# A change to a kernel

A Trainium2 kernel in raw Bass. Each change is traced through the code before it is run; then its result is given, and at the end why.

## The inputs

From the reference program:

~~~python
kernel_name = 'mk_xattn_ffn_d4_seqx_r4_d018c2'
~~~

The reference program's inputs, by name, type and shape:

~~~text
x: float32 [8, 256, 256]
ctx_1024: float32 [8, 256, 256]
mask_BxS2_bk0: bool [8, 256]
mask_Bx1xSxS2_bf0: bool [8, 1, 256, 256]
L0_xattn_Wk: float32 [256, 256]
L0_xattn_Wq: float32 [256, 256]
L0_xattn_Wv: float32 [256, 256]
L0_xattn_Wo: float32 [256, 256]
L0_ffn_gate_w: float32 [256, 8]
L0_ffn_w1: float32 [8, 256, 1024]
L0_ffn_b1: float32 [8, 1024]
L0_ffn_w2: float32 [8, 1024, 256]
L0_ffn_b2: float32 [8, 256]
L1_xattn_ln_x_w: float32 [256]
L1_xattn_ln_x_b: float32 [256]
L1_xattn_ln_l_w: float32 [256]
L1_xattn_ln_l_b: float32 [256]
L1_xattn_Wq: float32 [256, 512]
L1_xattn_Wkv: float32 [256, 1024]
L1_xattn_q_scale: float32 [64]
L1_xattn_k_scale: float32 [64]
L1_xattn_Wo: float32 [512, 256]
L1_xattn_ln_o_w: float32 [256]
L1_xattn_ln_o_b: float32 [256]
L1_ffn_W_in: float32 [256, 1024]
L1_ffn_b_in: float32 [1024]
L1_ffn_W_out: float32 [1024, 256]
L1_ffn_b_out: float32 [256]
L2_xattn_ln_media_w: float32 [256]
L2_xattn_ln_media_b: float32 [256]
L2_xattn_ln_lat_w: float32 [256]
L2_xattn_ln_lat_b: float32 [256]
L2_xattn_Wq: float32 [256, 512]
L2_xattn_Wk: float32 [256, 512]
L2_xattn_Wv: float32 [256, 512]
L2_xattn_Wout: float32 [512, 256]
L2_ffn_Wg: float32 [256, 8]
L2_ffn_bg: float32 [8]
L2_ffn_W1: float32 [8, 256, 512]
L2_ffn_b1: float32 [8, 512]
L2_ffn_W2: float32 [8, 512, 256]
L2_ffn_b2: float32 [8, 256]
L3_xattn_wq_w: float32 [256, 256]
L3_xattn_wq_b: float32 [256]
L3_xattn_wk_w: float32 [256, 256]
L3_xattn_wk_b: float32 [256]
L3_xattn_wv_w: float32 [256, 256]
L3_xattn_wv_b: float32 [256]
L3_xattn_wo_w: float32 [256, 256]
L3_xattn_wo_b: float32 [256]
L3_xattn_ln_g: float32 [256]
L3_xattn_ln_b: float32 [256]
L3_ffn_w1: float32 [1024, 256]
L3_ffn_b1: float32 [1024]
L3_ffn_w2: float32 [256, 1024]
L3_ffn_b2: float32 [256]
~~~

## The kernel

This version passes the check below. Parts that the changes do not touch are left out, as marked.

~~~python
import numpy as np
import concourse.bass as bass
import concourse.mybir as mybir
from contextlib import ExitStack
ACT = mybir.ActivationFunctionType
ALU = mybir.AluOpType
AX = mybir.AxisListType
F32 = mybir.dt.float32
F32R = mybir.dt.float32r
BF16 = mybir.dt.bfloat16
U8 = mybir.dt.uint8
I32 = mybir.dt.int32
# ... lines 13 to 23 left out
def _lay_rows():
    o = 0
    for name, n in (("low", 256), ("lob", 256), ("bout", 256), ("bk", 256), ("bv", 256), ("bo", 256),
                    ("lng", 256), ("lnb", 256), ("fb1", 1024), ("fb2", 256), ("bg", 8)):
# ... lines 28 to 33 left out
    def __init__(self, sem, step=1, base=0):
        self.sem, self.step, self.base = sem, step, base
    def after(self, n):
        return Flag(self.sem, self.step, self.base + n * self.step)
class Seat:
    def __init__(self, e, sem):
        self.e, self.sem, self.n, self.met = e, sem, 0, {}
    def wait_ge(self, flag, n):
        value = flag.base + n * flag.step
        if n > 0 and self.met.get(id(flag.sem), 0) < value:
            self.e.wait_ge(flag.sem, value)
            self.met[id(flag.sem)] = value
# ... lines 46 to 49 left out
    def settle(self, n=None):
        n = self.n if n is None else n
# ... lines 52 to 54 left out
    def chain(self, ins):
        self.mark(ins)
        self.settle()
# ... lines 58 to 61 left out
    def bank(self, k):
        return self.banks[self.at[k] % len(self.banks)]
# ... lines 64 to 66 left out
def region(base, own=F32):
    state = [0]
    def take(words, dt=own, **dims):
# ... lines 70 to 72 left out
        if dt is not own:
# ... lines 74 to 84 left out
class Core:
    def __init__(self, nc, io, out, ctx):
# ... lines 87 to 90 left out
        self.stat_of = {}
        sb = self.sb
        self.X = sb("X", [128, 16, 256])
# ... lines 94 to 108 left out
        self.st = sb("st", [128, 8, 6])
        self.mv = sb("mv", [128, 16, 2])
        self.mv2 = sb("mv2", [128, 16, 2])
        self.cmv = sb("cmv", [128, 16, 2])
        self.crs = sb("crs", [128, 16])
        self.rs = sb("rs", [128, 16])
# ... lines 115 to 123 left out
    def arena(self, name, words, dt=F32):
        if self.scope is None:
# ... lines 126 to 130 left out
    def flag(self, name, events=0, step=1):
        if name not in self.flags:
            self.flags[name] = Flag(self.ctx.enter_context(self.nc.semaphore(name)), step)
            self.used[name] = 0
        f = self.flags[name].after(self.used[name])
        self.used[name] += events
        return f
# ... lines 138 to 140 left out
        o, _ = COLS[name]
        return self.cols[:, o + j:o + j + 1]
    def row(self, name):
        o, n = ROWS[name]
        return self.rows[:, o:o + n]
    def bank(self, i):
        return self.banks[i][:, :]
    def stats(self, v, dst, src, t, flag=None):
        v.chain(v.e.bn_stats(self.st[:, t % 8, :], src))
        ins = v.e.bn_aggr(dst, self.st[:, t % 8, :])
        if flag is not None:
            ins.then_inc(flag.sem, 1)
    def rstd(self, g, dst, var, n, flag, eps=1e-5, op=ALU.add):
        g.chain(g.e.tensor_scalar(dst, var, eps, None, op))
        g.e.tensor_tensor(dst, dst, self.nhalf[:, 0:n], ALU.pow).then_inc(flag.sem, 1)
    def residual(self, v, t, src, heir, flag=None):
        if flag is None:
            v.chain(v.e.tensor_tensor(self.X[:, t, :], src, self.X[:, t, :], ALU.add))
        else:
            v.e.tensor_tensor(self.X[:, t, :], src, self.X[:, t, :], ALU.add).then_inc(flag[0].sem, 1)
            v.wait_ge(*flag)
        if heir:
            self.stats(v, self.mv[:, t, :], self.X[:, t, :], t, self.stat_of[heir] if t % 4 == 3 else None)
class Fence:
    def __init__(self, k, own=("pe", "dv", "ac", "po")):
# ... lines 166 to 175 left out
class Norm:
    def __init__(self, k, tag, slots, affine=None, twice=False, fresh=False, hook=None):
# ... lines 178 to 180 left out
        self.rsd = k.flag("n_rs", 4)
        self.tok = k.flag("n_tok", 4)
        self.tr = k.flag("n_tr", 8)
        self.ha = k.flag("n_ha", 4)
        self.hd = k.flag("n_hd", 4)
        k.stat_of[tag] = self.stat
# ... lines 187 to 193 left out
    def pe(self, t, behind=None):
        k = self.k
        for g in range(4):
# ... lines 197 to 199 left out
            for c in range(2):
                b = k.banks[(2 * g + c) % 4]
                if g >= 2:
                    t.wait_ge(self.ha if c == 0 else self.hd, g - 1)
                for j in range(4):
                    ins = t.e.transpose(b[:, j * 128:(j + 1) * 128], self.keep(4 * g + j)[:, c * 128:(c + 1) * 128], k.ident[:, :])
                ins.then_inc(self.tr.sem, 1)
            if behind and g:
                behind(g - 1)
        if behind:
            behind(3)
    def dv(self, v, amid=None):
        k = self.k
        for what, g in self.order():
# ... lines 214 to 216 left out
            elif what == "stat" and self.fresh:
                v.wait_ge(k.setup.x[g], 1)
                for t in T:
                    ins = v.e.bn_stats(k.st[:, t % 8, :], k.X[:, t, :])
                v.chain(ins)
                for t in T:
                    ins = v.e.bn_aggr(k.mv[:, t, :], k.st[:, t % 8, :])
                ins.then_inc(self.stat.sem, 1)
                k.setup.group_dv(v, g)
            elif what == "norm":
                v.wait_ge(self.rsd, g + 1)
                if 4 * g >= len(self.slots):
                    v.wait_ge(self.tr, 2 * (g - len(self.slots) // 4) + 2)
                    if self.hook:
                        v.settle()
                for t in T:
                    ins = v.e.tensor_scalar(self.keep(t), k.X[:, t, :], k.mv[:, t, 0:1], k.rs[:, t:t + 1], ALU.subtract, ALU.mult)
                ins.then_inc(self.tok.sem, 1)
                if amid and g == 0:
                    amid()
            elif what == "turn":
                if self.hook:
                    v.wait_ge(self.tok, g + 1)
                    for t in T:
                        self.hook(v, t, self.keep(t))
                v.wait_ge(self.tr, 2 * g + 2)
                o, i = k.HT[:, 1, g * 512:(g + 1) * 512], k.bank((2 * g + 1) % 4)
                if self.affine:
                    w, b = self.affine
                    ins = v.e.tensor_scalar(o, i, k.col(w, 1), k.col(b, 1), ALU.mult, ALU.add)
# ... lines 247 to 255 stand in the diff
            o, i = k.HT[:, 0, g * 512:(g + 1) * 512], k.bank((2 * g) % 4)
            if self.affine:
                w, b = self.affine
                ins = a.e.activation(o, i, ACT.Identity, scale=k.col(w, 0), bias=k.col(b, 0))
# ... lines 260 to 268 stand in the diff
                g.chain(g.e.tensor_scalar(dst, var, 1.0 + eps, eps * eps, ALU.mult, ALU.add))
# ... lines 270 to 275 stand in the diff
class Setup:
    def __init__(self, k):
        self.k = k
        self.idn, self.cst, self.causal = k.dma("b2", 1), k.dma("cst", 4), k.dma("mk", 1)
        self.x, self.ctx = [k.dma(f"gather{i}", 1) for i in range(4)], [k.dma(f"gather{i}", 1) for i in range(4, 8)]
        self.w0, self.rows, self.gates = k.dma("w0", 4), k.dma("rows", 1), k.dma("gw", 2)
        self.z0, self.z2 = k.dma("z0", 3), k.dma("z2", 5)
        self.made = k.flag("made", 1)
        self.tr, self.ca, self.cd = k.flag("ctx_tr", 8), k.flag("ctx_a", 4), k.flag("ctx_d", 4)
        self.cst_ = k.flag("ctx_stat", 1)
        self.crs = k.flag("ctx_rs", 1)
        self.ctx0 = k.WB[:, 0:4096].rearrange("p (t d) -> p t d", t=16)
# ... lines 288 to 291 left out
    def sp(self, s):
# ... lines 293 to 295 left out
        for g in range(4):
            s.e.dma_start(k.X[:, 4 * g:4 * g + 4, :], x[:, 4 * g:4 * g + 4, :]).then_inc(self.x[g].sem, 16)
# ... lines 298 to 303 left out
        s.e.dma_start(k.rows[:, :], io["rows"].to_broadcast([128, NROW])).then_inc(self.rows.sem, 16)
# ... lines 305 to 308 left out
        for name, blank, flag in (("sorted_h0", "blank0", self.z0), ("sorted_h2", "blank2", self.z2)):
# ... lines 310 to 313 left out
    def po(self, g):
        g.wait_ge(self.made, 1)
# ... lines 316 to 324 left out
    def group_dv(self, v, g):
        v.wait_ge(self.tr, 2 * g + 2)
        v.e.tensor_copy(self.k.ctxT[:, 1, g * 512:(g + 1) * 512], self.k.bank(4 + (2 * g + 1) % 4)).then_inc(self.cd.sem, 1)
    def stats_dv(self, v, i):
        k, T = self.k, (2 * i, 2 * i + 1)
        if i < 8:
            for t in T:
                ins = v.e.bn_stats(k.st[:, t % 8, :], self.ctx0[:, t, :])
            v.chain(ins)
            for t in T:
                ins = v.e.bn_aggr(k.cmv[:, t, :], k.st[:, t % 8, :])
# ... lines 336 to 344 left out
    def ac(self, a):
        c = self.k.io["ctx"].rearrange("(t p) d -> p t d", p=128)
        for g in range(4):
            a.e.dma_start(self.ctx0[:, 4 * g:4 * g + 4, :], c[:, 4 * g:4 * g + 4, :]).then_inc(self.ctx[g].sem, 16)
    def group_ac(self, a, g):
        a.wait_ge(self.tr, 2 * g + 1)
# ... lines 351 to 353 left out
    def group_pe(self, t, g):
        k = self.k
        t.wait_ge(self.ctx[g], 1)
        for c in range(2):
# ... lines 358 to 362 left out
            ins.then_inc(self.tr.sem, 1)
    def between(self, g):
        return (0, 1, 2) if g == 0 else (3,) if g == 1 else ()
class Layer0Attention:
    QUADS = 32
    def __init__(self, k):
# ... lines 369 to 373 left out
        self.norm = Norm(k, "l0", tiles(rb(2048, t=8, d=256)), fresh=True)
# ... lines 375 to 379 left out
        self.O = [rb(1024, q=4, n=256) for _ in range(2)]
# ... lines 381 to 388 left out
        self.opd, self.ores = f("outp", 8), f("res", 8)
# ... lines 390 to 409 left out
    def free(self, t, key):
        was = self.T.before(key)
        if was is None:
# ... lines 413 to 436 left out
    def pe_piece(self, t, kind, b, j):
        k, u = self.k, self.k.setup
        bk = k.bank(self.T.bank((kind, b, j)))
# ... lines 440 to 456 left out
        elif kind == "ot":
            t.wait_ge(self.oev, 2 * b + 2)
            for q in range(4):
                ins = t.e.transpose(bk[:, q * 128:(q + 1) * 128], self.O[b % 2][:, q, j * 128:(j + 1) * 128], k.ident[:, :])
# ... lines 461 to 505 left out
        b, c, o, _ = self.heads(n)
# ... lines 507 to 516 left out
    def values(self, t, n):
        b, _, _, heads = self.heads(n)
# ... lines 519 to 523 left out
        O = self.k.bank(4)
        for j in range(2):
            for x, h in enumerate(heads):
                ins = t.e.matmul(O[32 * x:32 * x + 32, n % 2 * 256:n % 2 * 256 + 256], self.V[b % 2][:, j, h, :],
# ... lines 528 to 534 left out
        bk = k.bank(self.T.bank((kind, b, j)))
# ... lines 536 to 549 left out
    def ac(self, a):
        k = self.k
        self.norm.ac(a)
        a.wait_ge(k.setup.cst, 4)
        for p in self.first:
            self.ac_piece(a, *p)
        for n, (mid, end) in enumerate(self.steps):
            for x in range(4):
                if n < self.QUADS:
                    u = 4 * n + x
                    P, m = self.P[u % 8], 2 * (u % 8)
                    a.wait_ge(self.maxed, u + 1)
                    for h in range(2):
                        ins = a.e.activation(P[:, h * 256:(h + 1) * 256], P[:, h * 256:(h + 1) * 256], ACT.Exp, scale=-1.0,
                                             bias=self.mx[:, m + h:m + h + 1])
                    ins.then_inc(self.exped.sem, 1)
                if x == 2:
                    for p in mid:
                        self.ac_piece(a, *p)
                for y in {1: (0, 1), 3: (3,)}.get(x, ()):
                    u = 4 * (n - 1) + y
                    if 0 <= u < 4 * self.QUADS:
                        self.turn_out(a, u)
                        a.e.activation(self.PT[y], k.bank(self.T.bank(("unit", u, 0))), ACT.Copy).then_inc(self.pt.sem, 1)
            for p in end:
                self.ac_piece(a, *p)
            if n >= 3 and n % 2:
                b, h = divmod((n - 3) // 2, 2)
                a.wait_ge(self.pved, n - 1)
                a.wait_ge(self.ott, 2 * (b - 1))
                a.e.activation(self.O[b % 2][:, 2 * h:2 * h + 2, :], k.bank(4).rearrange("p (q n) -> p q n", q=2), ACT.Copy).then_inc(self.oev.sem, 1)
        for p in self.last:
            self.ac_piece(a, *p)
    def dv_piece(self, v, kind, b, j):
        k = self.k
        bk = k.bank(self.T.bank((kind, b, j)))
# ... lines 586 to 593 left out
        elif kind == "ot":
# ... lines 595 to 599 left out
            v.e.tensor_tensor(self.On[:, j, :].rearrange("p (n d) -> p n d", d=16), o[:, :, 0:16],
                              rc.rearrange("p (n o) -> p n o", o=1).to_broadcast([128, 16, 16]), ALU.mult).then_inc(self.onrm.sem, 1)
        elif kind == "out":
            v.wait_ge(self.opd, b + 1)
            k.residual(v, 2 * b, bk[:, 0:256], "e0")
            k.residual(v, 2 * b + 1, bk[:, 256:512], "e0", (self.ores, b + 1))
# ... lines 606 to 639 left out
    def po(self, g):
        self.norm.po(g)
        self.k.setup.factors(g)
    def sp(self, s):
        pass
class Experts:
    SHIFTED, SELECTED, PLACED, KNOWN, GATED = 1, 2, 3, 4, 5
    def __init__(self, k, tag, heir, ff, topk, nt, temp, bias, nwb):
        self.k, self.tag, self.heir, self.ff, self.topk, self.nt, self.temp, self.bias, self.nwb = \
            k, tag, heir, ff, topk, nt, temp, bias, nwb
# ... lines 650 to 654 left out
        self.Hn = A[:, 10752:14880].rearrange("p (t d) -> p t d", t=16)
        self.norm = Norm(k, tag, tiles(self.Hn[:, :, 0:256]))
# ... lines 657 to 674 left out
        self.ys, self.first_gelu = [r(256) for _ in range(3)], r(1)
# ... lines 676 to 696 left out
    def pe(self, t):
# ... lines 698 to 702 left out
        bk, n = k.bank(7), self.n
# ... lines 704 to 714 left out
        for i in range(self.nt):
# ... lines 716 to 721 left out
            if self.biased(i) is not None:
# ... lines 723 to 731 left out
        k, bk = self.k, self.k.bank(7)
# ... lines 733 to 739 left out
    def turn_pe(self, t, i):
# ... lines 741 to 745 left out
        if self.biased(i) is not None:
# ... lines 747 to 767 left out
    def ac(self, a):
        k, nf, nq = self.k, self.nf, self.nq
        self.fence.pass_(a, "ac")
        self.norm.ac(a)
        a.wait_ge(self.routing, self.SHIFTED)
        a.e.activation(self.E, self.E, ACT.Exp).then_inc(self.exped.sem, 1)
        a.e.activation(self.first_gelu, k.nhalf[:, 0:1], ACT.Gelu)
        for i in range(self.nt):
            w, g = self.w[i % self.nwb], self.gb[i % 2]
            a.wait_ge(self.dn, i - 1)
            for q in range(nq):
                at = i * nq + q
                a.wait_ge(self.up_q, at + 1)
                for j in range(4):
                    ft = 4 * q + j
                    a.e.activation(g[:, ft, :], k.bank(at % 4)[:, j * 128:(j + 1) * 128], ACT.Gelu,
                                   bias=w[:, 4 * self.ff + ft:4 * self.ff + ft + 1]).then_inc(self.gel.sem, 1)
    def over(self, x):
        return x.rearrange("p (t o) -> p t o", o=1).to_broadcast([128, 16, 8])
    def select(self, v):
        k, e, L, E, M, S = self.k, v.e, self.L, self.E, self.M, self.S
        topk, m1, bc = self.topk, self.m1, self.over
        revb = k.rev[:, :].rearrange("p (o e) -> p o e", o=1).to_broadcast([128, 16, 8])
        v.wait_ge(self.logits, 1)
        lg = k.bank(7)[:, 0:128].rearrange("p (t e) -> p t e", e=8)
        if self.bias is not None:
            v.chain(e.tensor_tensor(L, lg, self.bias.rearrange("p (o e) -> p o e", o=1).to_broadcast([128, 16, 8]), ALU.add))
# ... lines 795 to 797 left out
        v.chain(e.tensor_reduce(m1, L, AX.X, ALU.max))
        e.tensor_tensor(E, L, bc(m1), ALU.subtract).then_inc(self.routing.sem, 1)
        for c in range(topk):
            if c:
                v.chain(e.tensor_scalar(S[:, 0, :, :], M[:, c - 1, :, :], -3.0e38, None, ALU.mult))
                v.chain(e.tensor_tensor(L, L, S[:, 0, :, :], ALU.add))
                v.chain(e.tensor_reduce(m1, L, AX.X, ALU.max))
            v.chain(e.tensor_tensor(M[:, c, :, :], L, bc(m1), ALU.is_equal))
            v.chain(e.tensor_tensor(M[:, c, :, :], M[:, c, :, :], revb, ALU.mult))
            v.chain(e.tensor_reduce(m1, M[:, c, :, :], AX.X, ALU.max))
            v.chain(e.tensor_tensor(M[:, c, :, :], M[:, c, :, :], bc(m1), ALU.is_equal))
    def worth(self, v):
# ... lines 810 to 812 left out
        v.chain(e.tensor_reduce(d, E, AX.X, ALU.add))
        v.chain(e.reciprocal(d, d))
        v.chain(e.tensor_tensor(E, E, bc(d), ALU.mult))
        for c in range(topk):
            v.chain(e.tensor_tensor(S[:, c, :, :], E, M[:, c, :, :], ALU.mult))
            v.chain(e.tensor_reduce(gv[:, c, :], S[:, c, :, :], AX.X, ALU.add))
# ... lines 819 to 828 left out
    def route(self, v):
# ... lines 830 to 833 left out
        bk = k.bank(7)
# ... lines 835 to 844 left out
        v.chain(e.tensor_tensor(exc, inc, tot, ALU.subtract))
        v.chain(e.tensor_tensor(exc, exc, pre, ALU.add))
        v.chain(e.tensor_scalar(nb[0], inc[:, n - 1, :], 63.5, 1.0 / 128, ALU.add, ALU.mult))
        v.chain(e.tensor_scalar(nb[0], nb[0], MAGIC, MAGIC, ALU.add, ALU.subtract))
# ... lines 849 to 856 left out
        v.chain(e.tensor_tensor(nb[0], T, nb[0], ALU.subtract))
        v.chain(e.tensor_scalar(nb[0], nb[0], 128.0, None, ALU.mult))
        v.chain(e.tensor_tensor(exc, exc, nb[0].rearrange("p (o e) -> p o e", o=1).to_broadcast([128, n, 8]), ALU.add))
        v.chain(e.tensor_tensor(exc, exc, Mf, ALU.mult))
        v.chain(e.tensor_reduce(self.posf, exc, AX.X, ALU.add))
        e.tensor_copy(self.pos, self.posf).then_inc(self.routing.sem, 1)
        v.chain(e.tensor_tensor(self.cmpb[0:1, :, :], T[0:1, :].rearrange("p (o e) -> p o e", o=1).to_broadcast([1, nt, 8]),
                                k.iota[0:1, 0:nt].rearrange("p (i o) -> p i o", o=1).to_broadcast([1, nt, 8]), ALU.is_le))
        v.chain(e.tensor_reduce(self.exf[0:1, :], self.cmpb[0:1, :, :], AX.X, ALU.add))
        e.tensor_scalar(self.ex[0:1, :], self.exf[0:1, :], 7.0, None, ALU.min).then_inc(self.routing.sem, 1)
    def dv(self, v):
# ... lines 868 to 880 left out
        for i in range(nt):
# ... lines 882 to 887 left out
            v.e.tensor_copy(self.ys[i % 3], k.bank(4 + i % 2)[:, 0:256]).then_inc(self.yc.sem, 1)
            for other in self.beside:
                other.step_dv(v, i)
    def finish(self, v, g):
# ... lines 892 to 903 left out
        ins.then_inc(k.stat_of[self.heir].sem, 1)
# ... lines 905 to 914 left out
    def po(self, g):
        k, n = self.k, self.n
        self.fence.pass_(g, "po")
        self.norm.po(g)
        g.wait_ge(self.routing, self.PLACED)
        g.wait_ge(*self.cleared)
        g.wait_ge(self.norm.tok, 4)
        for c in range(self.topk):
            g.wait_ge(self.sc, 16 * c)
            g.chain(g.e.tensor_copy(self.Hn[:, :, 256:258].bitcast(I32),
                                    k.ids[:, c, :].rearrange("p (t o) -> p t o", o=1).to_broadcast([128, 16, 2])))
            for t in range(16):
                g.e.indirect_dma_start(out=self.h, out_offset=bass.IndirectOffsetOnAxis(ap=self.pos[:, c * 16 + t:c * 16 + t + 1], axis=0),
                                       in_=self.Hn[:, t, :], in_offset=None).then_inc(self.sc.sem, 16)
        for i in range(self.nt):
            g.wait_ge(self.yc, i + 1)
            g.e.indirect_dma_start(out=self.y, out_offset=bass.IndirectOffsetOnAxis(ap=self.place[:, i:i + 1], axis=0),
                                   in_=self.ys[i % 3], in_offset=None).then_inc(self.ay[i % 3].sem, 16)
# ... lines 933 to 966 left out
class Perceiver:
    N = 128
    def __init__(self, k, which, heir, affine_x, affine_z):
        self.k, self.which, self.heir, self.affine_x = k, which, heir, affine_x
# ... lines 971 to 973 left out
        self.norm = Norm(k, f"p{which}", tiles(keep.rearrange("p (t d) -> p t d", t=8)), affine_z, twice=True)
# ... lines 975 to 998 left out
        if which == 1:
            self.sq, self.ssd, self.rn, self.nrm, self.zt = (f(n, 48) for n in ("p_sq", "p_ss", "p_rn", "p_nrm", "ztr"))
            self.ost, self.orn, self.oy, self.oa = f("ost", 8), f("orn", 8), f("oy", 8), f("oa", 8)
# ... lines 1002 to 1048 left out
    def free_m(self, t, key):
        was = self.M.before(key)
        if was is None:
# ... lines 1052 to 1061 left out
    def free_z(self, seat, key):
        was = self.Z.before(key)
        if was is None:
# ... lines 1065 to 1070 left out
    def rows_of(self, seat, b, j):
        k = self.k
        if j == 0:
            seat.wait_ge(self.cxe, b + 1)
            return self.xT[b % 2]
        self.norm.ready(seat, 2 * b)
        return k.HT[:, :, b * 256:b * 256 + 256]
    def pe_piece(self, t, kind, g, j, s):
# ... lines 1079 to 1099 left out
        elif s == 0:
# ... lines 1101 to 1106 left out
            x = self.rows_of(t, b, half)
# ... lines 1108 to 1118 left out
        elif s == 3:
            z, T, e = self.kn[self.Z.bank(key)], k.bank(5), 3 * g + j
            was = self.U.before(key)
            if was is not None:
# ... lines 1123 to 1177 left out
    def ac_piece(self, a, kind, g, j, s):
        k, key = self.k, (kind, g, j)
        if kind == "context":
            if s == 2:
                w, bias = self.affine_x
# ... lines 1183 to 1187 left out
                for c in range(2):
                    ins = a.e.activation(self.xT[g % 2][:, c, :], bk[:, c * 256:(c + 1) * 256], ACT.Identity,
                                         scale=k.col(w, c), bias=k.col(bias, c))
# ... lines 1191 to 1210 left out
    def ac(self, a):
        k = self.k
        self.fence.pass_(a, "ac")
        for p in self.early:
            self.ac_piece(a, *p)
        self.norm.ac(a)
        for p in self.first:
            self.ac_piece(a, *p)
        for i in range(0, self.N + 4, 2):
            for x in range(2):
                if i < self.N:
                    m = (i + x) % 4
                    P = self.P[m]
                    a.wait_ge(self.maxed, i + x + 1)
                    if self.which == 1:
                        ins = a.e.activation(P, P, ACT.Exp, scale=-1.0, bias=self.mx[:, m:m + 1], accum_out=self.sm[:, m:m + 1])
                    else:
                        a.wait_ge(self.turned, i + x - 3)
                        ins = a.e.activation(P, k.bank(x), ACT.Exp, bias=self.mx[:, m:m + 1], accum_out=self.sm[:, m:m + 1])
                    ins.then_inc(self.exped.sem, 1)
            for x in range(2):
                for at in (i + x, i + x + 0.5):
                    for p in self.pieces(at):
                        self.ac_piece(a, *p)
                u = i - 2 + x
                if 0 <= u < self.N:
                    _, _, h, o = self.of_unit(u)
                    a.wait_ge(self.turned, u + 1)
                    a.wait_ge(self.pved, u // 4 - 1)
                    a.e.activation(self.PT[u // 4 % 2][o][:, :, h * 128:(h + 1) * 128], k.bank(2 + u % 2).rearrange("p (k n) -> p k n", k=4),
                                   ACT.Copy).then_inc(self.pt.sem, 1)
            if i % 8 == 2 and 0 <= i - 10 < self.N:
                b, hg = divmod((i - 10) // 8, 2)
                a.wait_ge(self.pved, (i - 10) // 4 + 2)
                a.wait_ge(self.opm, b)
                a.e.activation(self.OT[:, 2 * hg:2 * hg + 2, :], k.bank(4).rearrange("p (c n) -> p c n", c=2), ACT.Copy).then_inc(self.oev.sem, 1)
    def dv_piece(self, v, kind, g, j, s):
        k, key = self.k, (kind, g, j)
        if kind == "context":
            if s == 0:
                v.wait_ge(self.ax, g + 1)
                v.wait_ge(k.setup.crs, 1)
                for i in range(2):
                    t = 2 * g + i
                    ins = v.e.tensor_scalar(self.xn[:, i, :], self.xn[:, i, :], k.cmv[:, t, 0:1], k.crs[:, t:t + 1], ALU.subtract, ALU.mult)
                ins.then_inc(self.cxn.sem, 1)
        elif kind == "out":
            if self.which == 2:
                if s == 2:
                    bk = k.bank(self.M.bank(key))
                    v.wait_ge(self.opm, g + 1)
                    k.residual(v, 2 * g, bk[:, 0:256], self.heir)
                    k.residual(v, 2 * g + 1, bk[:, 256:512], self.heir, (self.opx, g + 1))
                return
            bk = k.bank(self.M.bank(key))
            if s == 2:
                v.wait_ge(self.opm, g + 1)
                k.stats(v, k.mv2[:, 2 * g, :], bk[:, 0:256], 0)
                k.stats(v, k.mv2[:, 2 * g + 1, :], bk[:, 256:512], 1, self.ost)
            elif s == 3:
                y = self.kn[self.Z.bank(key)]
                v.wait_ge(self.ost, g + 1)
                v.wait_ge(self.orn, g + 1)
                self.free_z(v, key)
                for i in range(2):
                    t = 2 * g + i
                    ins = v.e.tensor_scalar(y[:, i * 256:(i + 1) * 256], bk[:, i * 256:(i + 1) * 256], k.mv2[:, t, 0:1], k.rs[:, t:t + 1],
                                            ALU.subtract, ALU.mult)
                ins.then_inc(self.oy.sem, 1)
            elif s == 5:
                y = self.kn[self.Z.bank(key)]
                v.wait_ge(self.oa, g + 1)
                k.residual(v, 2 * g, y[:, 0:256], self.heir)
                k.residual(v, 2 * g + 1, y[:, 256:512], self.heir, (self.opx, g + 1))
        elif j < 3:
            e = 3 * g + j
            if self.which == 1 and s == 1:
                v.wait_ge(self.sq, e + 1)
                v.wait_ge(self.nrm, e - 2)
                v.e.tensor_reduce(self.ss[e % 3], self.kn[self.Z.bank(key)].rearrange("p (h d) -> p h d", h=8), AX.X, ALU.add).then_inc(self.ssd.sem, 1)
            elif self.which == 1 and s == 2:
# ... lines 1292 to 1294 left out
                v.e.tensor_tensor(z, k.bank(self.M.bank(key)).rearrange("p (h d) -> p h d", h=8),
                                  self.ss[e % 3].rearrange("p (h o) -> p h o", o=1).to_broadcast([128, 8, 64]), ALU.mult).then_inc(self.nrm.sem, 1)
# ... lines 1297 to 1338 left out
    def largest(self, v, u):
# ... lines 1340 to 1347 left out
        else:
            v.wait_ge(self.exped, u - 3)
            v.e.tensor_reduce(self.mx[:, m:m + 1], k.bank(u % 2), AX.X, ALU.max, negate=True).then_inc(self.maxed.sem, 1)
    def po_piece(self, q, kind, g, j, s):
# ... lines 1352 to 1359 left out
        elif kind == "out" and s == 2:
            q.wait_ge(self.ost, g + 1)
            k.rstd(q, k.rs[:, 2 * g:2 * g + 2], k.mv2[:, 2 * g:2 * g + 2, 1], 2, self.orn)
        elif kind == "out" and s == 4:
            y = self.kn[self.Z.bank((kind, g, j))]
            q.wait_ge(self.oy, g + 1)
            for i in range(2):
                v = y[:, i * 256:(i + 1) * 256]
                q.chain(q.e.tensor_tensor(v, v, k.row("low"), ALU.mult))
                ins = q.e.tensor_tensor(v, v, k.row("lob"), ALU.add)
# ... lines 1370 to 1372 left out
    def mask(self, q, b):
# ... lines 1374 to 1376 left out
        q.e.tensor_scalar(self.mb[b % 2][:, 0:256], self.mk[:, b * 256:(b + 1) * 256], 1.0, BIG, ALU.subtract, ALU.mult).then_inc(self.masked.sem, 1)
    def po(self, q):
        self.fence.pass_(q, "po")
        if self.which == 1:
            q.wait_ge(self.k.setup.rows, 1)
            for b in range(2):
                ins = q.e.memset(self.mb[b][:, 256:512], 0.0)
            ins.then_inc(self.mzero.sem, 1)
            self.mask(q, 0)
        self.norm.po(q)
        if self.which == 1:
            for p in self.first:
                self.po_piece(q, *p)
            for i in range(2 * self.N + 8):
                for p in self.pieces(i / 2):
                    self.po_piece(q, *p)
            for p in self.last:
                self.po_piece(q, *p)
# ... lines 1395 to 1397 left out
    def sp_first(self, s):
        self.fence.meet(s, "sp")
        self.load_context(s, 0)
        if self.which == 1:
            s.e.dma_start(self.mk, self.k.io["mask1"].to_broadcast([128, 2048])).then_inc(self.a_mk.sem, 16)
# ... lines 1403 to 1422 left out
class Layer1Ffn(Beside):
    def __init__(self, k, heir):
        self.k, self.heir = k, heir
# ... lines 1426 to 1428 left out
        self.norm = Norm(k, "f1", tiles(r(2048, t=8, d=256)), hook=self.absmax)
# ... lines 1430 to 1441 left out
        self.dn, self.res = f("down", 16), f("res", 16)
# ... lines 1443 to 1446 left out
    def absmax(self, v, t, s):
        v.mark(v.e.tensor_reduce(self.am[:, t:t + 1], s, AX.X, ALU.max, apply_absolute_value=True))
    def pe(self, t):
# ... lines 1450 to 1474 left out
        for n in range(4):
            for j in range(4):
                i = 4 * n + j
                bk = k.bank(4 + i % 3)
                t.wait_ge(self.res, i - 2)
# ... lines 1480 to 1490 left out
    def spread_dv(self, v, dst, src, nth):
        b = self.k.bank(7)
        v.settle()
        v.e.tensor_reduce(dst, src, AX.X, ALU.max).then_inc(self.amax.sem, 1)
        v.wait_ge(self.amt, 2 * nth - 1)
        v.e.tensor_reduce(dst[0:1, :], b[0:1, 0:128], AX.X, ALU.max).then_inc(self.amr.sem, 1)
# ... lines 1497 to 1499 left out
    def step_dv(self, v, i):
        e, aw, sw, iw = v.e, self.aw, self.sw, self.iw
        if i in (0, 1):
            v.wait_ge(*self.ready_w)
            v.mark(e.tensor_reduce(aw[:, 8 * i:8 * i + 8], (self.WI, self.WO)[i], AX.X, ALU.max, apply_absolute_value=True))
# ... lines 1505 to 1510 left out
        elif 3 <= i < 19:
# ... lines 1512 to 1515 left out
            if c < 8:
                ins = e.tensor_scalar(w, w, MAGIC, None, ALU.subtract)
            else:
                ins = e.tensor_scalar(w, w, MAGIC, iw[:, c:c + 1], ALU.subtract, ALU.mult)
            if i == 18:
                ins.then_inc(self.wdone.sem, 1)
    def parts(self, v, n):
        u, hi, lo = self.xr[n % 2], self.XP[:, :, n, 0, :], self.XP[:, :, n, 1, :]
        v.chain(v.e.tensor_scalar(hi, u, MAGIC, None, ALU.subtract))
        v.e.scalar_tensor_tensor(out=lo, in0=u, scalar=MAGIC, in1=hi, op0=ALU.subtract, op1=ALU.subtract).then_inc(self.hq.sem, 1)
    def rounded(self, v, i):
        h = self.hid[i // 4][:, i % 4 * 2:i % 4 * 2 + 2, :]
        v.wait_ge(self.hrd, i + 1)
        v.e.tensor_scalar(h, h, MAGIC, self.sc[:, 5:6], ALU.subtract, ALU.mult).then_inc(self.hidq.sem, 1)
    def dv(self, v):
# ... lines 1531 to 1538 left out
        v.wait_ge(self.norm.ha, 4)
# ... lines 1540 to 1542 left out
        for n in range(4):
            for f in range(8):
# ... lines 1545 to 1548 left out
                ins = e.tensor_reduce(self.gm[:, 8 * n + f:8 * n + f + 1], self.hid[n][:, f, :], AX.X, ALU.max, apply_absolute_value=True)
# ... lines 1550 to 1557 left out
        for n in range(4):
            for j in range(4):
# ... lines 1560 to 1562 left out
                v.chain(e.tensor_tensor(k.X[:, t, :], k.X[:, t, :], k.row("bout"), ALU.add))
                v.wait_ge(self.dn, t + 1)
                k.residual(v, t, k.bank(4 + t % 3)[:, 0:256], self.heir, (self.res, t + 1))
    def ac(self, a):
        k = self.k
        self.fence.pass_(a, "ac")
        for n in range(4):
            c, q = divmod(n, 2)
            a.wait_ge(self.wturn, n + 1)
            a.e.activation(self.W1[:, c, q * 512:(q + 1) * 512], k.bank(4 + n % 2), ACT.Copy).then_inc(self.wev.sem, 1)
        self.norm.ac(a)
        a.wait_ge(self.amb, 2)
        a.wait_ge(self.norm.ha, 4)
        a.wait_ge(self.norm.hd, 4)
        for n in range(4):
            if n < 3:
                a.wait_ge(self.hq, n)
                a.e.activation(self.xr[(n + 1) % 2], k.HT[:, :, (n + 1) * 512:(n + 2) * 512], ACT.Copy,
                               scale=self.sc[:, 1:2], bias=MAGIC).then_inc(self.xrd.sem, 1)
            for f in range(8):
                at = 8 * n + f
                a.wait_ge(self.up, at + 1)
                a.e.activation(self.hid[n][:, f, :], k.bank(at % 4), ACT.Gelu, scale=self.iw[:, f:f + 1],
                               bias=k.col("bin", f)).then_inc(self.gel.sem, 1)
        a.wait_ge(self.amb, 4)
        for i in range(16):
            h = self.hid[i // 4][:, i % 4 * 2:i % 4 * 2 + 2, :]
            a.e.activation(h, h, ACT.Copy, scale=self.sc[:, 4:5], bias=MAGIC).then_inc(self.hrd.sem, 1)
    def po(self, g):
        self.fence.pass_(g, "po")
        self.norm.po(g)
class Layer3Attention(Beside):
    def __init__(self, k, heir):
        self.k, self.heir = k, heir
        r = region(k.arena("x3a", 14336))
        self.Hn = r(4096, t=16, d=256)
        self.norm = Norm(k, "x3", tiles(self.Hn))
        self.a_m = k.dma("mask0", 1)
        self.pen = k.small[:, 0:16]
# ... lines 1602 to 1608 stand in the diff
        self.am, self.ad, self.cm, self.ca = f("x3_am", 8), f("x3_ad", 8), f("x3_cm", 8), f("x3_ca", 8)
        self.om, self.od, self.st, self.rn = f("outp", 8), f("x3_od", 8), f("ost", 8), f("orn", 8)
        self.yn, self.ya, self.res = f("oy", 8), f("oa", 8), f("res", 8)
        self.penned = f("x3_pen", 1)
        self.fence = Fence(k)
        walk = []
        for i in range(10):
            for what, b in (("Q", i), ("C", i - 1), ("O", i - 2)):
                if 0 <= b < 8:
                    walk.append((what, b))
        self.R = Turns((4, 5, 6, 7, 0, 1, 2, 3), walk)
        k.leave()
# ... lines 1621 to 1626 left out
    def free(self, t, key):
        was = self.R.before(key)
        if was is not None:
            what, b = was
            t.wait_ge({"Q": self.qb, "C": self.ca, "O": self.od}[what], b + 1)
# ... lines 1632 to 1634 left out
        for h, w, flag, was in ((0, self.wk, self.km, self.kb), (1, self.wv, self.vm, self.vb)):
# ... lines 1636 to 1661 left out
    def keys_dv(self, v, b):
        k = self.k
        for h, dst, bias, done, flag in ((0, self.Ks, "bk", self.km, self.kb), (1, self.Vs, "bv", self.vm, self.vb)):
# ... lines 1665 to 1667 left out
            v.e.tensor_tensor(dst[b % 2], bk.rearrange("p (a n) -> p a n", a=2),
                              k.row(bias).rearrange("p (o n) -> p o n", o=1).to_broadcast([128, 2, 256]), ALU.add).then_inc(flag.sem, 1)
# ... lines 1670 to 1672 left out
    def amid_dv(self, v, n):
        k, b = self.k, n
        if b < 8:
            v.wait_ge(self.am, b + 1)
            v.e.tensor_tensor(self.As[b].rearrange("p (c n) -> p c n", c=2), k.bank(6)[:, 0:256].rearrange("p (c n) -> p c n", c=2),
                              k.blk[:, :].rearrange("p (o n) -> p o n", o=1).to_broadcast([128, 2, 128]), ALU.mult).then_inc(self.ad.sem, 1)
        if b + 2 < 8:
            self.keys_dv(v, b + 2)
    def step_dv(self, v, i):
        if i == 0:
            v.wait_ge(self.a_m, 1)
            v.mark(v.e.tensor_reduce(self.pen, self.mk, AX.X, ALU.max))
        elif i == 1:
            v.settle()
            v.e.tensor_scalar(self.pen, self.pen, -3.0e38, 3.0e38, ALU.mult, ALU.mult).then_inc(self.penned.sem, 1)
    def pe(self, t):
# ... lines 1689 to 1692 left out
        for i in range(10):
            if i == 2:
                self.norm.ready(t, 15)
            if i < 8:
                lo = i * 256
                bk = k.bank(self.R.bank(("Q", i)))
# ... lines 1699 to 1706 left out
            if 0 <= b < 8:
                bk = k.bank(self.R.bank(("C", b)))
# ... lines 1709 to 1713 left out
                                     start=True, stop=True)
                ins.then_inc(self.cm.sem, 1)
            b = i - 2
            if 0 <= b < 8:
                bk = k.bank(self.R.bank(("O", b)))
                self.free(t, ("O", b))
                t.wait_ge(self.ca, b + 1)
                for a in range(2):
                    for c in range(2):
                        ins = t.e.matmul(bk[:, a * 256:(a + 1) * 256], self.Cs[b % 2][:, c, a * 128:(a + 1) * 128], self.wo[:, c, :],
                                         start=c == 0, stop=c == 1)
                ins.then_inc(self.om.sem, 1)
# ... lines 1726 to 1732 stand in the diff
                a.wait_ge(self.qm, i + 1)
                a.wait_ge(self.cm, i - 2)
                for c in range(2):
                    ins = a.e.activation(self.Qs[i % 3][:, c, :], bk[:, c * 256:(c + 1) * 256], ACT.Identity, bias=k.col("bq", c))
                ins.then_inc(self.qb.sem, 1)
            b = i - 1
            if 0 <= b < 8:
                a.wait_ge(self.cm, b + 1)
                a.wait_ge(self.om, b - 1)
                a.e.activation(self.Cs[b % 2], k.bank(self.R.bank(("C", b))).rearrange("p (c n) -> p c n", c=2), ACT.Copy).then_inc(self.ca.sem, 1)
    def dv(self, v):
        k = self.k
        self.fence.pass_(v, "dv")
        self.norm.dv(v)
# ... lines 1747 to 1791 stand in the diff
                k.rstd(g, k.rs[:, 2 * i:2 * i + 2], k.mv2[:, 2 * i:2 * i + 2, 1], 2, self.rn)
            b = i - 1
# ... lines 1794 to 1805 stand in the diff
    SEGS = 25
    def __init__(self, k):
        self.k = k
        r = region(k.arena("f3a", 10240))
        rb = region(k.WB)
        wq = region(k.WA[:, 6144:8192])
        self.wq = [wq(1024, dt=BF16, k=2, n=1024), wq(1024, dt=BF16, k=8, n=256)]
        self.sc = k.small[:, 560:568]
        self.hs = [rb(1024) for _ in range(4)]
        self.scr = [[rb(256) for _ in range(2)], [rb(1024) for _ in range(2)]]
        self.hb = [r(512, dt=BF16) for _ in range(3)]
        self.hT = [r(512, dt=BF16, k=8, n=128) for _ in range(3)]
# ... lines 1818 to 1820 left out
        self.ys = [r(256) for _ in range(3)]
        self.stt = k.small[:, 128:384].rearrange("p (t s) -> p t s", t=16)
        k.stat_of["f3"] = self.stat = k.flag("n_stat", 4)
        self.rn = k.flag("n_rs", 4)
# ... lines 1825 to 1829 left out
        q = ("sqr", "top", "rsd", "cut", "mul", "inv", "rnd", "out", "tr", "ev")
        self.q = [{a: f(f"f3_{a}{j}", n) for a in q} for j in range(2)]
        self.dn, self.yd, self.res = f("down", n), f("y", n), f("f3_res", n)
# ... lines 1833 to 1860 left out
    def step_dv(self, v, i):
        e, sc = v.e, self.sc
        if i in (2, 3):
            v.wait_ge(*self.ready_w)
            j = i - 2
            e.tensor_reduce(sc[:, 4 * j:4 * j + 1], self.w[j].rearrange("p k n -> p (k n)"), AX.X, ALU.add,
# ... lines 1867 to 1871 left out
        elif 8 <= i < 14:
# ... lines 1873 to 1877 left out
            elif s == 1:
                v.mark(e.tensor_scalar(w, w, MAGIC, 1.0, ALU.subtract, ALU.min))
            else:
                e.tensor_scalar(self.wq[j], w, -1.0, None, ALU.max).then_inc(self.wready.sem, 1)
    def pe(self, t):
        k = self.k
        self.fence.pass_(t, "pe")
        for i, s in self.walk():
            if s in (8, 20):
                j = 0 if s == 8 else 1
                d = (self.xb, self.hb)[j][i % 3]
                T = k.bank(self.T.bank((i, j))).bitcast(BF16)
                was = self.T.before((i, j))
                if was is not None:
# ... lines 1892 to 1895 left out
                ins.then_inc(self.q[j]["tr"].sem, 1)
# ... lines 1897 to 1913 left out
    def ac(self, a):
        k = self.k
        self.fence.pass_(a, "ac")
        for i, s in self.walk():
            j = 0 if s < 11 else 1
            q, c = self.q[j], self.stt[:, i, 8 * j:8 * j + 4]
            src = self.xs[i % 4] if j == 0 else self.hs[i % 4]
            if s in (1, 13):
                a.wait_ge(self.xn if j == 0 else self.gel, i + 1)
                a.wait_ge(q["sqr"], i - 1)
                a.e.activation(self.scr[j][i % 2], src, ACT.Square, accum_out=c[:, 0:1]).then_inc(q["sqr"].sem, 1)
            elif s in (3, 15):
                a.wait_ge(q["rsd"], i + 1)
                a.wait_ge(q["top"], i + 1)
                a.e.activation(src, src, ACT.Copy, scale=c[:, 0:1]).then_inc(q["mul"].sem, 1)
            elif s in (7, 19):
                a.wait_ge(q["rnd"], i + 1)
                a.wait_ge(q["tr"], i - 2)
                a.e.activation((self.xb, self.hb)[j][i % 3], src, ACT.Copy, bias=-MAGIC).then_inc(q["out"].sem, 1)
            elif s in (9, 21):
                T = k.bank(self.T.bank((i, j))).bitcast(BF16)
                a.wait_ge(q["tr"], i + 1)
                a.wait_ge(self.up if j == 0 else self.dn, i - 2)
                if j == 0:
                    ins = a.e.activation(self.xT[i % 3], T[:, 0:256].rearrange("p (k n) -> p k n", k=2), ACT.Copy)
                else:
                    ins = a.e.activation(self.hT[i % 3], T.rearrange("p (k n) -> p k n", k=8), ACT.Copy)
                ins.then_inc(q["ev"].sem, 1)
            elif s == 12:
                a.wait_ge(self.hd, i + 1)
                h = self.hs[i % 4]
                a.e.activation(h, h, ACT.Gelu).then_inc(self.gel.sem, 1)
    def dv(self, v):
        k, e, sc = self.k, v.e, self.sc
        self.fence.pass_(v, "dv")
        for i, s in self.walk():
# ... lines 1950 to 1952 left out
            if s == 0:
                v.wait_ge(self.rn, i // 4 + 1)
                v.wait_ge(self.q[0]["out"], i - 3)
                e.tensor_scalar(src, k.X[:, i, :], k.mv[:, i, 0:1], k.rs[:, i:i + 1], ALU.subtract, ALU.mult).then_inc(self.xn.sem, 1)
            elif s in (1, 13):
                v.wait_ge(self.xn if j == 0 else self.gel, i + 1)
                e.tensor_reduce(c[:, 1:2], src, AX.X, ALU.max, apply_absolute_value=True).then_inc(q["top"].sem, 1)
# ... lines 1960 to 1962 left out
                e.tensor_scalar(c[:, 1:2], c[:, 1:2], c[:, 0:1], 1e-5, ALU.mult, ALU.max).then_inc(q["cut"].sem, 1)
# ... lines 1964 to 1975 left out
            elif s == 11:
# ... lines 1977 to 1979 left out
                for x in range(2):
                    ins = e.scalar_tensor_tensor(out=h[:, x * 512:(x + 1) * 512], in0=k.bank((2 * i + x) % 4), scalar=scale,
                                                 in1=k.row("fb1")[:, x * 512:(x + 1) * 512], op0=ALU.mult, op1=ALU.add)
                ins.then_inc(self.hd.sem, 1)
            elif s == 23:
                v.wait_ge(self.dn, i + 1)
                v.wait_ge(self.res, i - 2)
                e.scalar_tensor_tensor(out=self.ys[i % 3], in0=k.bank(6 + i % 2)[:, 0:256], scalar=self.stt[:, i, 11:12], in1=k.row("fb2"),
                                       op0=ALU.mult, op1=ALU.add).then_inc(self.yd.sem, 1)
    def po(self, g):
        k = self.k
        self.fence.pass_(g, "po")
        for i in range(4):
            g.wait_ge(self.stat, i + 1)
            k.rstd(g, k.rs[:, 4 * i:4 * i + 4], k.mv[:, 4 * i:4 * i + 4, 1], 4, self.rn)
        for i, s in self.walk():
            j = 0 if s < 11 else 1
            q, c = self.q[j], self.stt[:, i, 8 * j:8 * j + 4]
            if s in (2, 14):
                g.wait_ge(q["sqr"], i + 1)
                g.chain(g.e.tensor_scalar(c[:, 0:1], c[:, 0:1], 1.0 / (1024 if j else 256), 1e-5, ALU.mult, ALU.add))
                g.e.tensor_tensor(c[:, 0:1], c[:, 0:1], k.nhalf[:, 0:1], ALU.pow).then_inc(q["rsd"].sem, 1)
            elif s == 24:
                g.wait_ge(self.yd, i + 1)
                g.e.tensor_tensor(k.X[:, i, :], k.X[:, i, :], self.ys[i % 3], ALU.add).then_inc(self.res.sem, 1)
    def sp(self, s):
# ... lines 2006 to 2008 left out
        for g in range(4):
            s.wait_ge(self.res, 4 * g + 4)
            s.e.dma_start(ov[:, 4 * g:4 * g + 4, :], k.X[:, 4 * g:4 * g + 4, :]).then_inc(s_out.sem, 16)
# ... lines 2012 to 2014 left out
        self.k, self.base, self.after, self.loads = k, region(base), after, []
    def place(self, name, parts):
        flag = self.k.dma(name, len(parts))
# ... lines 2018 to 2024 left out
        for view, src, flag in self.loads:
            s.e.dma_start(view, src).then_inc(flag.sem, 16)
def build(nc, io, out):
    ctx = ExitStack()
    with ctx:
# ... lines 2030 to 2036 left out
        e2 = Experts(k, "e2", "x3", 512, 2, 39, 5.0, k.row("bg"), 4)
# ... lines 2038 to 2057 left out
        p1.norm.source, x3.norm.source = e0.finish, e2.finish
# ... lines 2059 to 2064 left out
        own = {n: ctx.enter_context(nc.semaphore("own_" + n)) for n in ("pe", "dv", "ac", "po", "sp")}
# ... lines 2066 to 2076 left out
        def _(eng):
            seat = Seat(eng, own["ac"])
            for stage in stages:
                stage.ac(seat)
        @block.gpsimd
        def _(eng):
            seat = Seat(eng, own["po"])
            for stage in stages:
                stage.po(seat)
# ... lines 2086 to 2155 left out
~~~

## The check

Each version is built for the chip and then run in the instruction-level simulator with its race detector on. The run must end, and the outputs must be finite and agree with the reference within bounds. A version can fail by a data race, a semaphore race, a deadlock, NaN or inf, wrong values, a read of memory that it has not written, or a refusal by the build. The simulator fills memory that was never written with NaN and refuses most reads of bytes that still belong to an earlier tile. The race detector takes semaphore waits and drains, with what follows from them, as order. Queue order serves between TensorE's matmuls and transposes, except in the row-tile case below; on another engine it does not order a compute instruction's write after an earlier compute instruction's read, whatever the distance. It also counts as data races, when nothing orders them, two engines on one PSUM bank and 32-partition quadrant, reads included; two matmuls from different row tiles of one tiling mode into one bank and quadrant; and two Pool instructions in which different Q7 cores both read or both write the same 16 partitions, the cores being counted from each operand's start partition. A wait on an engine's compute instruction covers its earlier compute instructions. Most reads of SBUF or PSUM bytes last written under another tensor's name are refused, padding included.

## Change 1, to the kernel above

~~~diff
--- before.py
+++ after.py
@@ -247,9 +247,11 @@
                 else:
                     ins = v.e.tensor_copy(o, i)
                 ins.then_inc(self.hd.sem, 1)
-    def ac(self, a):
+    def ac(self, a, behind=None):
         k = self.k
         for g in range(4):
+            if behind and g:
+                behind(g - 1)
             for c in k.setup.between(g) if self.fresh else ():
                 k.setup.group_ac(a, c)
             a.wait_ge(self.tr, 2 * g + 1)
@@ -260,9 +262,13 @@
             else:
                 ins = a.e.activation(o, i, ACT.Copy)
             ins.then_inc(self.ha.sem, 1)
-    def po(self, g):
+        if behind:
+            behind(3)
+    def po(self, g, behind=None):
         k, eps = self.k, 1e-5
         for j in range(4):
+            if behind and j >= 2:
+                behind(j - 2)
             dst, var = k.rs[:, 4 * j:4 * j + 4], k.mv[:, 4 * j:4 * j + 4, 1]
             g.wait_ge(self.stat, j + 1)
             if self.twice:
@@ -270,6 +276,9 @@
             else:
                 g.chain(g.e.tensor_scalar(dst, var, eps, None, ALU.add))
             g.e.tensor_tensor(dst, dst, k.nhalf[:, 0:4], ALU.pow).then_inc(self.rsd.sem, 1)
+        if behind:
+            behind(2)
+            behind(3)
     def ready(self, seat, t):
         seat.wait_ge(self.ha, t // 4 + 1)
         seat.wait_ge(self.hd, t // 4 + 1)
@@ -1602,7 +1611,8 @@
         self.Cs = [r(512, a=2, n=256) for _ in range(2)]
         self.Qs = [r(512, a=2, n=256) for _ in range(3)]
         self.As = [k.ctxT[:, 0, b * 256:(b + 1) * 256] for b in range(8)]
-        self.ys = [r(256) for _ in range(6)]
+        self.ys = [r(512, a=2, d=256) for _ in range(3)]
+        self.ha, self.hb = k.flag("x3_qb", 4), k.flag("orn", 4)
         f = k.flag
         self.km, self.vm, self.qm = f("keys", 8), f("x3_vm", 8), f("queries", 8)
         self.kb, self.vb, self.qb = f("x3_kb", 8), f("x3_vb", 8), f("x3_qb", 8)
@@ -1726,7 +1736,7 @@
     def ac(self, a):
         k = self.k
         self.fence.pass_(a, "ac")
-        self.norm.ac(a)
+        self.norm.ac(a, lambda j: self.penalty(a, j))
         for i in range(9):
             if i < 8:
                 bk = k.bank(self.R.bank(("Q", i)))
@@ -1747,45 +1757,55 @@
         for i in range(10):
             b = i
             if b < 8:
-                bk, y = k.bank(self.R.bank(("O", b))), self.rows_of(b)
+                bk, y = k.bank(self.R.bank(("O", b))), self.ys[b % 3]
                 v.wait_ge(self.om, b + 1)
-                v.wait_ge(self.penned, 1)
+                v.wait_ge(self.hb, b // 2 + 1)
                 v.wait_ge(self.res, b - 2)
-                for a in range(2):
-                    ins = v.e.tensor_tensor(y[a], bk[:, a * 256:(a + 1) * 256], k.row("bo"), ALU.add)
-                ins.then_inc(self.od.sem, 1)
+                v.e.tensor_tensor(y, bk.rearrange("p (a n) -> p a n", a=2), self.Hn[:, 2 * b:2 * b + 2, :], ALU.add).then_inc(self.od.sem, 1)
                 v.wait_ge(self.od, b + 1)
                 for a in range(2):
-                    t = 2 * b + a
-                    ins = v.e.scalar_tensor_tensor(out=y[a], in0=self.Hn[:, t, :], scalar=self.pen[:, t:t + 1], in1=y[a], op0=ALU.add, op1=ALU.add)
-                v.chain(ins)
-                for a in range(2):
-                    ins = v.e.bn_stats(k.st[:, (2 * b + 2 + a) % 8, :], y[a])
+                    ins = v.e.bn_stats(k.st[:, (2 * b + 2 + a) % 8, :], y[:, a, :])
                 v.chain(ins)
                 for a in range(2):
                     ins = v.e.bn_aggr(k.mv2[:, 2 * b + a, :], k.st[:, (2 * b + 2 + a) % 8, :])
                 ins.then_inc(self.st.sem, 1)
             b = i - 1
             if 0 <= b < 8:
-                y = self.rows_of(b)
+                y = self.ys[b % 3]
                 v.wait_ge(self.st, b + 1)
                 v.wait_ge(self.rn, b + 1)
                 for a in range(2):
                     t = 2 * b + a
-                    ins = v.e.tensor_scalar(y[a], y[a], k.mv2[:, t, 0:1], k.rs[:, t:t + 1], ALU.subtract, ALU.mult)
+                    ins = v.e.tensor_scalar(y[:, a, :], y[:, a, :], k.mv2[:, t, 0:1], k.rs[:, t:t + 1], ALU.subtract, ALU.mult)
                 ins.then_inc(self.yn.sem, 1)
             b = i - 2
             if 0 <= b < 8:
-                y = self.rows_of(b)
+                x = k.X[:, 2 * b:2 * b + 2, :]
                 v.wait_ge(self.ya, b + 1)
-                k.residual(v, 2 * b, y[0], self.heir)
-                k.residual(v, 2 * b + 1, y[1], self.heir, (self.res, b + 1))
-    def rows_of(self, b):
-        return [self.ys[2 * b % 6 + a] for a in range(2)]
+                v.e.tensor_tensor(x, self.ys[b % 3], x, ALU.add).then_inc(self.res.sem, 1)
+                v.wait_ge(self.res, b + 1)
+                for a in range(2):
+                    ins = v.e.bn_stats(k.st[:, (2 * b + a) % 8, :], x[:, a, :])
+                v.chain(ins)
+                for a in range(2):
+                    ins = v.e.bn_aggr(k.mv[:, 2 * b + a, :], k.st[:, (2 * b + a) % 8, :])
+                if b % 2:
+                    ins.then_inc(k.stat_of[self.heir].sem, 1)
+    def added(self, g, j):
+        k = self.k
+        h = self.Hn[:, 4 * j:4 * j + 4, :]
+        g.wait_ge(self.ha, j + 1)
+        g.e.tensor_tensor(h, h, k.row("bo").rearrange("p (o n) -> p o n", o=1).to_broadcast([128, 4, 256]), ALU.add).then_inc(self.hb.sem, 1)
+    def penalty(self, a, j):
+        a.wait_ge(self.norm.tr, 2 * j + 2)
+        a.wait_ge(self.penned, 1)
+        for t in range(4 * j, 4 * j + 4):
+            ins = a.e.activation(self.Hn[:, t, :], self.Hn[:, t, :], ACT.Identity, bias=self.pen[:, t:t + 1])
+        ins.then_inc(self.ha.sem, 1)
     def po(self, g):
         k = self.k
         self.fence.pass_(g, "po")
-        self.norm.po(g)
+        self.norm.po(g, lambda j: self.added(g, j))
         for i in range(9):
             if i < 8:
                 g.wait_ge(self.st, i + 1)
@@ -1794,12 +1814,10 @@
             if b < 0:
                 continue
             g.wait_ge(self.yn, b + 1)
-            for y in self.rows_of(b):
-                g.chain(g.e.tensor_tensor(y, y, k.row("lng"), ALU.mult))
-                ins = g.e.tensor_tensor(y, y, k.row("lnb"), ALU.add)
-                if y is self.rows_of(b)[0]:
-                    g.chain(ins)
-            ins.then_inc(self.ya.sem, 1)
+            y = self.ys[b % 3]
+            w, s = (k.row(n).rearrange("p (o n) -> p o n", o=1).to_broadcast([128, 2, 256]) for n in ("lng", "lnb"))
+            g.chain(g.e.tensor_tensor(y, y, w, ALU.mult))
+            g.e.tensor_tensor(y, y, s, ALU.add).then_inc(self.ya.sem, 1)
     def ahead_sp(self, s):
         s.e.dma_start(self.mk, self.k.io["mask0"].rearrange("(t p) n -> p t n", p=128)).then_inc(self.a_m.sem, 16)
 class Layer3Ffn(Beside):
~~~

### Trace

1. Hunks in order.
 - `Norm.ac` gains `behind`, called with g-1 before group g, and with 3 at the end.
 - `Norm.po` gains `behind`, called with j-2 at j=2 and 3, then 2 and 3 after the loop.
 - x3 `ys`: six 256-word tiles become three 512-word tiles. New flags `self.ha` on "x3_qb" (4) and `self.hb` on "orn" (4) are taken before the 8-event `qb` and `rn` on the same names.
 - `ac` passes `penalty`.
 - `dv` has one add per block from the "O" bank and `Hn`, merged stats, and an inlined residual.
 - `added` (Pool) and `penalty` (ACT) rewrite `Hn` in place.
 - `po` passes `added` and does the last affine on whole [128,2,256] tiles.

2. Do the shared semaphores confuse waits? `flag` returns `after(self.used[name])` and then adds the events. On "x3_qb", `ha` covers 1..4 and `qb` 5..12. ACT makes all twelve increments: four inside `norm.ac`, then eight in the loop below it. On "orn", with p1's 8 counted first, `hb` covers 9..12 and `rn` 13..20, all by Pool. The four `added` calls precede every `rstd`. Each semaphore is raised by one engine in its own order, and the Trainium skill's PSUM page calls the ScalarE and GpSimdE queues strict FIFO. No wait can be met by a foreign increment.

3. `Seat.met` skips a wait whose value is already met on that semaphore. DVE trips: i=0 waits `hb` 1 (9); i=1 waits `hb` 1 (skipped), then `rn` 1 (13); i=2 wants `hb` 2 (10), skipped since 13 is met. Is `Hn` group 1 then ready? Value 13 comes from the first `rstd`, issued after `added(3)`, so all four groups are covered. The skip is sound, and it holds to i=7 (`hb` 4 = 12).

4. Does the new interleaving deadlock? Pool gives rsd 1 and 2, then `added(0)` wants `ha` 1. ACT gives it at g=1 after its group 0 copy (`tr` 1), then `tr` 2 and `penned`. PE group 0 needs the group 0 rows, which DVE "norm" 0 makes after rsd 1 only. Group 0 and 1 transposes have no `ha`/`hd` wait (`if g >= 2`).
 Pool then gives rsd 3 and, at j=3, `added(1)` wants `ha` 2: ACT at g=2, `tr` 4, DVE "norm" 1, rsd 2, already given. Then rsd 4, so groups 2 and 3 follow.
 On ACT, `penalty(g-1)` waits `tr` 2g while the next line waits 2g+1 anyway. `penalty(3)` waits `tr` 8; its last transpose needs norm `hd` 3, which DVE gives without Pool's `added(2)`. The lines of `order()` are left out, but "norm" g waits only rsd g+1. `penned` comes from `step_dv` at i=1, run beside an earlier stage. No cycle.

5. In-place `Hn`: DVE writes a tile, PE transposes it, ACT rewrites it, Pool rewrites it, DVE reads it. ACT waits `tr` 2j+2, the second column's transposes, so both columns of the group have been read. The write by DVE reaches ACT through tok, PE and `tr`. Pool waits `ha` j+1, set on the last of four activations, which covers the earlier three. DVE block b reads rows 2b, 2b+1, in group b//2, and waits `hb` b//2+1. The x3 norm has no `hook`, so "turn" does not read `Hn`; queries read `k.HT`. Ordered at every hand-over.

6. Operand legality and values. The ACT bias is `self.pen[:, t:t+1]`, a [128,1] fp32 operand; `Identity` computes in+bias. Pool reads `Hn` and `k.row("bo")`, both SBUF; Pool waited for `setup.rows` in p1. The DVE add has one PSUM input (`bk`) and one SBUF input, within the PSUM page's limit of one PSUM tensor. Sum before: (bk+bo)+(Hn+pen). Now: bk+((Hn+pen)+bo). Only rounding order differs.

7. `ys` reuse: 3×512 = 1536 words, as 6×256, so no growth. Block b writes slot b%3 after `res` b-2, the X add of block b-3, which is the last reader of that slot. At b=3, `res` 1 was raised at i=2. At b=7, `res` 5 came from i=6. Block B rewrites y in place after `st` b+1, covering both `bn_stats`. Pool starts after `yn`, chains multiply before add, and DVE waits `ya`. Each hand-over has a wait.

8. Does the `k.st` scratch collide? Block A at i uses slots (2i+2)%8 and the next; block C at i uses (2i-4)%8, equal to (2i+4)%8. C at i-1 therefore used the same slots as A at i. C's closing `bn_aggr` is no longer followed by its own wait, and a DVE write after a read needs one. A at i issues the add with `od`, then `v.wait_ge(self.od, b + 1)` before `bn_stats`; that covers all earlier DVE instructions, C's `bn_aggr` included. For C, the `res` b+1 wait stands before its `bn_stats`. Trip i=3: C at i=2 used slots 0,1; A at i=3 uses 8%8=0,1, after `od` 4. At i=8 and 9 only B and C run, and `res` serves. Closed by these two waits.

9. X and heir: the add is in place on rows 2b, 2b+1, then `res` b+1, then stats into `k.mv`. `if b % 2` raises the heir's stat at b=1,3,5,7, so four events, each after four rows, as t%4==3 did. `k.mv` readers of the norm (Pool variance, DVE mean) lie behind rsd and `od`. `k.rs` is rewritten by Pool after `st`, which covers DVE's norm reads.

10. PSUM: "O" banks are released by `od`, now on the only instruction that reads the bank; `free` waits `od` b+1 on it. The removed DVE wait on `penned` went with the DVE read of `pen`; ACT now carries it. No printed line still calls `rows_of` on x3.

11. Weighing: no fault was found. The riskiest new access is the in-place chain on `Hn` with its borrowed semaphores; it is closed by `a.wait_ge(self.norm.tr, 2 * j + 2)`, `g.wait_ge(self.ha, j + 1)` and `v.wait_ge(self.hb, b // 2 + 1)`. The remaining doubt lies in left-out lines of the DVE order and x3's PE start. The forecast is that the version passes.

Verdict before the run: it passes the check (chance of passing: 88 in 100).

### Result

The version passed the check. It also gave the right result on a Trainium2 chip.

## Why change 1 passed

A near version deadlocked:

~~~text
DeadlockException: Deadlock detected!
simulate(): machine quiescent with 40 timeline(s) still parked — deadlock:
  core 0 I-13454: parked on SemWait { wait: SyncWait { sync_type: semaphore, id: 123, ant_name: Some("n_rs"), wait_mode: sem_ge_imm, wait_value: Some(27), wait_reg: None }, receive_overhead_ns: 7 }
  core 0 I-17085: parked on SemWait { wait: SyncWait { sync_type: semaphore, id: 125, ant_name: Some("n_tr"), wait_mode: sem_ge_imm, wait_value: Some(53), wait_reg: None }, receive_overhead_ns: 8 }
[cut]
~~~

From that version to this one:

~~~diff
--- before.py
+++ after.py
@@ -1613,5 +1613,5 @@
         self.As = [k.ctxT[:, 0, b * 256:(b + 1) * 256] for b in range(8)]
         self.ys = [r(512, a=2, d=256) for _ in range(3)]
-        self.ha, self.hb = k.flag("n_ha", 4), k.flag("n_rs", 4)
+        self.ha, self.hb = k.flag("x3_qb", 4), k.flag("orn", 4)
         f = k.flag
         self.km, self.vm, self.qm = f("keys", 8), f("x3_vm", 8), f("queries", 8)
~~~

The likeliest place to break is the new handshake inside the norm: Pool calls `added` between its `rstd` steps and ACT calls `penalty` between its copies. It holds because `self.ha, self.hb = k.flag("x3_qb", 4), k.flag("orn", 4)` count only their own events. `added(0)`, issued before rsd 3, wants one "x3_qb" event, which `penalty(0)` gives at g=1.

In the near version both flags lay on the norm's own semaphores. `flag` hands out consecutive ranges, so x3's `ha` 1 meant the fifth "n_ha" event after the norm's base. By ACT's wait at g=2 that base has only four more: copy 0, `penalty(0)`, copy 1, `penalty(1)`. The fifth is copy 2, which waits for the group 2 transposes, hence DVE's norm 2, hence rsd 3, which Pool issues only after `added(0)`.

The message fits: "n_tr" at 53 is 48+5, `2 * g + 1` at g=2; "n_rs" at 27 is 24+3, `g + 1` at g=2. The owning engines are likely ACT and DVE; the message does not name them. The rule comes from the code: consecutive ranges on one semaphore need all events of the first to precede those of the second.

The trace in hindsight. Step 4 decided it, with step 2's "four inside `norm.ac`, then eight in the loop below it". Three details are false.
- Step 4: "its last transpose needs norm `hd` 3". At g=3, `g - 1` gives 2.
- Step 8: "no longer followed by its own wait". The old `stats` also ended on `bn_aggr` without a wait.
- Step 8: "At i=8 and 9 only B and C run". At i=9 only C runs, for b=7.

None alters the conclusion. The bases 9..12 in step 2 and the waits on `penned` and `order()` in step 4 rested on left-out lines; the pass settles that no deadlock or race arose from them in this run.

To carry over. When a change adds events that interleave with a phase's own, check that flags sharing a semaphore with consecutive ranges get all their earlier range's increments first; otherwise count what the first new wait really needs.
